# A change to a kernel

A Trainium2 kernel in raw Bass. Each change is traced through the code before it is run; then its result is given, and at the end why.

## The inputs

From the reference program:

~~~python
kernel_name = 'mk_decoder_preln_d1_seqx_r4_8e9115'
~~~

The reference program's inputs, by name, type and shape:

~~~text
x: float32 [2, 1024, 256]
ctx_1024: float32 [2, 77, 256]
L0_attn_Wc_down: float32 [256, 128]
L0_attn_Wq_up: float32 [128, 256]
L0_attn_Wkv_up: float32 [128, 32]
L0_attn_Wc_proj: float32 [256, 256]
L0_xattn_W_qkv: float32 [256, 768]
L0_xattn_b_qkv: float32 [768]
L0_xattn_W_out: float32 [256, 256]
L0_xattn_b_out: float32 [256]
L0_ffn_gate_w: float32 [14, 256]
L0_ffn_w1: float32 [14, 256, 512]
L0_ffn_b1: float32 [14, 512]
L0_ffn_w2: float32 [14, 512, 256]
L0_ffn_b2: float32 [14, 256]
~~~

## The kernel

This version passes the check below. Parts that the changes do not touch are left out, as marked.

~~~python
from contextlib import ExitStack
import concourse.bass as bass
from concourse import mybir
ALU = mybir.AluOpType
ACT = mybir.ActivationFunctionType
BF16 = mybir.dt.bfloat16
F16 = mybir.dt.float16
U32 = mybir.dt.uint32
I32 = mybir.dt.int32
F32 = mybir.dt.float32
AX_X = mybir.AxisListType.X
P = 128
EPS = 1e-5
CREDIT = 1
BIG = -1.0e30
UP = 64.0
SPLIT = 6
def decoder_layer(nc, x, ctx_in, w_down, w_qup, w_kvup, w_proj, w_qkv, b_qkv, w_out, b_out,
                  gate_w, w1, b1, w2, b2, out):
    B, T, D = x.shape
    S = ctx_in.shape[1]
    E, _, F = w1.shape
    HD = w_kvup.shape[1] // 2
    H = D // HD
    LAT = w_down.shape[1]
    C = D // P
    FC = F // P
    NT = T // P
    N = B * NT
    KQ = SPLIT * HD
    KM = KQ + 3
    HV = HD + 1
    HG = 4
    G = H // HG
    SCALE = float(HD) ** -0.5
    SP = 80
    NX = (2 * T * B + E * (P - 1)) // P
    NX += (NX + 1) % 2
    LEVELS = T * B // P
    WPE = C * F
    assert LAT == P and WPE == FC * D and KQ <= 96 and HG * P == 512 and S <= SP
    EARLY = 8
    ZERO = [(k, min(k + 2 * WPE // D, NX)) for k in range(0, NX, 2 * WPE // D)]
    with ExitStack() as stack:
        def sb(name, shape, dt=F32):
            return stack.enter_context(nc.sbuf_tensor(name, shape, dt))
        def sem(name):
            return stack.enter_context(nc.semaphore(name))
        ps = stack.enter_context(nc.psum_tensor("ps", [P, 8, 512], F32))
        def bank(k):
            return ps[:, k, :]
        X = sb("X", [P, N, D])
        WORDS = E * 2 * WPE
        BIGBUF = sb("BIGBUF", [P, WORDS])
# ... lines 55 to 70 left out
        QT = place([N, H, P], BF16)
        QF = place([NT, D + 2 * HD])
        QX = place([2, H, SPLIT, HD], BF16)
        qrest = place([H, HD])
        KX = place([NT, KQ + 16], BF16)
        KX2 = place([B, H, KQ + 16], BF16)[0:S]
        KV2 = place([B, 2 * D])[0:S]
        KT = place([B, T], BF16)
        LT = place([T])
# ... lines 80 to 84 left out
        XN = sb("XN", [P, NT, D])
        XT = sb("XT", [P, C, T])
        ARENA = sb("ARENA", [P, E * D])
        PR = ARENA[:, 0:3 * 2 * 512].rearrange("p (a u t) -> p a u t", a=3, u=2)
        YN = ARENA[:, 3 * 2 * 512:3 * 2 * 512 + 2 * D].rearrange("p (a d) -> p a d", a=2)
        b2all = ARENA[:].rearrange("p (e d) -> p e d", e=E)
        STG = [sb("STG", [P, 2 * WPE])[:], XN[:].rearrange("p n d -> p (n d)")]
        XN3 = sb("XN3", [P, N, D])
        taken[0] = 0
        CX = place([B, D], src=XN3)[0:S]
        CT = place([B, C, S], src=XN3)
# ... lines 96 to 99 left out
        VX = place([N, 32], src=XN3)
# ... lines 101 to 110 left out
        before = sb("before", [P, P], BF16)
# ... lines 112 to 118 left out
        KTBUF = sb("KTBUF", [P, 1, B * H * SP // 2])
# ... lines 120 to 124 left out
        MP = sb("MP", [P, 2, 3, H], BF16)
        MT = sb("MT", [3 * H, 2, P], BF16)
        rinv = sb("rinv", [P, 2, H])
        YF = XT[:, 0, :].rearrange("p (a t) -> p a t", a=2)
        YT = sb("YT", [P, 2, C, P])
# ... lines 130 to 154 left out
        earlier = sb("earlier", [P, E, E])
# ... lines 156 to 164 left out
        TE = sb("TE", [1, NX], I32)
        teh = sb("teh", [1, NX])
        TE3 = sb("TE3", [1, NX], I32)
        XG = XN[:, 0:2, :]
        X16 = XN[:, 2:4, :].rearrange("p a d -> p (a d)").bitcast(F16).rearrange("p (a h c t) -> p a h c t", a=2, h=2, c=C)
        YS = XN[:, 4:6, :]
        HF = XT[:, 0, :].rearrange("p (a f) -> p a f", a=2)
        H16 = XT[:, 1, :].bitcast(F16).rearrange("p (a h f) -> p a h f", a=2, h=2)
        RET = BIGBUF[:, 0:2 * N * D].rearrange("p (k n d) -> p k n d", k=2, n=N)
        FINAL = BIGBUF[:, 2 * N * D:3 * N * D].rearrange("p (n d) -> p n d", n=N)
        XS = nc.dram_tensor("sorted_in", (NX * P, D), F32, kind="Internal").ap()
        YD = nc.dram_tensor("sorted_out", (NX * P, D), F32, kind="Internal").ap()
        names = """w_loaded ctx_loaded consts zeros_set var_ready rstd_ready xn_ready xn_transposed
            xt_ready lat_done lat_ready qkv_done qf_ready qh_ready qm_ready qx_ready qx_transposed qt_ready kx_ready kx_transposed kt_ready
            cx_transposed ct_ready kv2_done kv2_ready kx2_ready kx2_transposed kt2_ready""".split()
        s = {k: sem(k) for k in names}
# ... lines 181 to 192 left out
        smallT, smallT_ready = sem("small_transposed"), sem("smallT_ready")
        v = {k: sem("x_" + k) for k in """var_ready rstd_ready xn_ready xn_transposed xt_ready q_done qf_ready qh_ready qm_ready qx_ready
            qx_transposed qt_ready smax_full smax_free mp_ready mt_full mt_ready st_full p_ready pv_done yf_ready yf_turned
            yn_ready yn_transposed yt_ready proj_done x2_ready""".split()}
        vrows = [sem("x_mrows_even"), sem("x_mrows_odd")]
        rt = {k: sem("r_" + k) for k in """var_ready rstd_ready xn_ready xn_transposed xt_ready lg_done lg_ready ex_ready
            hot_ready""".split()}
        zeros_ready, zeroed, b2_loaded = sem("zeros_ready"), sem("zeroed_loaded"), sem("b2_loaded")
# ... lines 201 to 213 left out
        LEAD = 2
        def max_tiles(i):
            keys = (i + 1) * P
            head = min(keys, 512)
            hb = 512 // head
            tiles = [(h, hb, 0, head, 0) for h in range(0, H, hb)]
            if keys > 512:
                hb = 512 // (keys - 512)
                tiles += [(h, hb, 512, keys - 512, 1) for h in range(0, H, hb)]
            return tiles
        def pairs(i):
            units = [(g, j) for j in range(i + 1) for g in range(G)]
            return [units[k:k + 2] for k in range(0, len(units), 2)]
        def schedule():
            order = []
            for n in range(min(LEAD, N)):
                order += [("max", n, k) for k in range(len(max_tiles(items[n][1])))] + [("mt", n, 0)]
            flat = [(n, p) for n in range(N) for p in range(len(pairs(items[n][1])))]
            order += [("st",) + flat[0]]
            for q, (n, p) in enumerate(flat):
                np_ = len(pairs(items[n][1]))
                maxima = []
                if n + LEAD < N:
                    m = [("max", n + LEAD, k) for k in range(len(max_tiles(items[n + LEAD][1])))]
                    maxima = m[len(m) * p // np_:len(m) * (p + 1) // np_]
                if n > 0 and p == 0:
# ... lines 240 to 256 left out
        order = schedule()
        ring = [o for o in order if o[0] in ("max", "mt")]
        ring_at = {o: k for k, o in enumerate(ring)}
        def maxima_to(r):
            return sum(o[0] == "max" for o in ring[:r + 1])
        def chunks(i):
            return 2 if (i + 1) * P > 512 else 1
# ... lines 264 to 269 left out
        def _(sp):
# ... lines 271 to 276 left out
            for n in range(N):
                sp.wait_ge(mt_ready, n + 1)
                b, i = items[n]
                for k in range(3):
                    sp.dma_start(QT[KQ + k:KQ + k + 1, b * NT + i, :, :],
                                 MT[k * H:(k + 1) * H, n % 2, :]).then_inc(mrows[n % 2], 16)
            sp.wait_ge(zeroed, 16 * len(ZERO))
# ... lines 284 to 289 left out
            with sp.Fori(0, B) as b:
                for i in range(NT):
                    sp.wait_ge(v["mt_ready"], CREDIT + b * NT + (i + 1))
                    for k in range(3):
                        sp.dma_start(QT[KQ + k:KQ + k + 1, bass.ds(b * NT + i, 1), :, :].rearrange("p n h t -> p (n h) t"),
                                     MT[k * H:(k + 1) * H, i % 2, :]).then_inc(vrows[i % 2], 16)
            for first_expert, done, turns in ((EARLY + 2, 2, (E - EARLY - 2) // 2), (0, E - EARLY, EARLY // 2)):
                with sp.Fori(0, turns) as u:
                    for a in range(2):
                        sp.wait_ge(w["hi_ready"], CREDIT + u * 2 + max(done + a - 1, 0))
                        sp.wait_ge(w["lo_ready"], CREDIT + u * 2 + max(done + a - 1, 0))
                        expert = bass.ds(u * 2 + (first_expert + a), 1)
                        sp.dma_start(STG[a][:, 0:WPE].rearrange("p (c f) -> p c f", c=C),
# ... lines 303 to 308 left out
            def load(u, c):
                if not isinstance(u, int) or u * 2 + c >= 2:
                    sp.wait_ge(e["xg_transposed"], CREDIT + u * 2 + (c - 1))
                sp.dma_start(XG[:, c % 2, :], XS[bass.ds((u * 2 + c) * P, P)]).then_inc(xg_loaded[c % 2], 16)
            def store(u, c):
                sp.wait_ge(e["y_ready"], CREDIT + u * 2 + (c + 1))
                sp.dma_start(YD[bass.ds((u * 2 + c) * P, P)], YS[:, c % 2, :]).then_inc(ys_stored[c % 2], 16)
# ... lines 316 to 332 left out
        def _(pool):
            chain = [0]
            def link(ins):
                chain[0] += 1
                ins.then_inc(pool_chain, 1)
                pool.wait_ge(pool_chain, chain[0])
            def stepper(b, base, per):
                local = [0]
                def step(ins):
                    local[0] += 1
                    assert local[0] <= per
                    ins.then_inc(pool_chain, 1)
                    pool.wait_ge(pool_chain, b * per + (base + local[0]))
                return step
# ... lines 347 to 390 left out
            def context_parts(b):
                pool.wait_ge(s["kv2_ready"], CREDIT + b + 1)
                k = KV2[:, b, 0:D].rearrange("p (h d) -> p h d", h=H)
                part = [KX2[:, b, :, q * HD:(q + 1) * HD] for q in range(SPLIT)]
                for q in (3, 5):
                    nc.gpsimd.tensor_copy(part[q], k)
                link(nc.gpsimd.tensor_copy(part[0], k))
                link(nc.gpsimd.tensor_tensor(krest2[:], k, part[0], ALU.subtract))
                nc.gpsimd.tensor_copy(part[4], krest2[:])
                link(nc.gpsimd.tensor_copy(part[1], krest2[:]))
                nc.gpsimd.tensor_copy(V2X[:, b, :, 0:HD], KV2[:, b, D:2 * D].rearrange("p (h d) -> p h d", h=H))
                nc.gpsimd.tensor_tensor(part[2], krest2[:], part[1], ALU.subtract).then_inc(s["kx2_ready"], 1)
            for n in range(N):
                if chunks(items[n][1]) == 1:
                    pool.wait_ge(smax_free, maxima_to(ring_at[("max", n, len(max_tiles(items[n][1])) - 1)]))
                else:
                    pool.wait_ge(nm_ready, sum(chunks(i) == 2 for _, i in items[:n + 1]))
# ... lines 408 to 432 left out
            with pool.Fori(0, B) as b:
                step = stepper(b, chain[0], 2 * NT)
                for i in range(NT):
                    pool.wait_ge(v["smax_free"], CREDIT + b * NT + (i + 1))
                    pool.wait_ge(v["mt_ready"], CREDIT + b * NT + max(i - 1, 0))
                    m = nm[:, i % 2, :]
                    pool.wait_ge(v["mp_ready"], CREDIT + b * NT + i)
# ... lines 440 to 444 left out
            chain[0] += B * 2 * NT
            pool.wait_ge(v["qt_ready"], CREDIT + N)
            for k in range(E - EARLY):
                pool.wait_ge(stg_loaded[k % 2], 32 * (k // 2 + 1))
# ... lines 449 to 468 left out
        def _(act):
            def apart(a):
                nc.scalar.copy(scratch_act[:, a:a + 1], ones_act[:])
            def first_parts(b, i, sems):
                act.wait_ge(sems["qx_transposed"], CREDIT + b * NT + max(i - 1, 0))
                nc.scalar.copy(QX[:, i % 2, :, 0:3, :],
                               bank(3 + i % 2)[:, 0:D].rearrange("p (h d) -> p h d", h=H).unsqueeze(2)
                               .to_broadcast([P, H, 3, HD])).then_inc(sems["qh_ready"], 1)
# ... lines 477 to 495 left out
            with act.Fori(0, B) as b:
                for i in range(NT):
                    act.wait_ge(s["xn_transposed"], CREDIT + b * NT + (i + 1))
                    act.wait_ge(s["lat_done"], CREDIT + b * 2)
                    nc.scalar.copy(XT[:, :, i * P:(i + 1) * P],
                                   bank(i % 2)[:, 0:C * P].rearrange("p (c t) -> p c t", c=C)).then_inc(s["xt_ready"], 1)
                    if i % 4 == 3:
                        g = i // 4
# ... lines 504 to 515 left out
            for kind, n, k in order:
# ... lines 517 to 522 left out
                elif kind == "st":
                    q = pair_at[(n, k)]
                    act.wait_ge(st_full, q + 1)
                    if q >= 3:
                        act.wait_ge(pv_done, q - 2)
                    nc.scalar.activation(PR[:, q % 3, :, :], ps[:, 2 * (q % 2):2 * (q % 2) + 2, :], ACT.Exp,
                                         scale=SCALE).then_inc(p_ready, 1)
                elif kind == "yf":
# ... lines 531 to 540 left out
            for b in range(B):
                act.wait_ge(s["kx2_transposed"], CREDIT + b + 1)
                nc.scalar.copy(KT2[0:KM, b, :, 0:S].rearrange("p (a h) s -> p a h s", a=2),
                               ps[:, 4 + 2 * b:6 + 2 * b, :].bitcast(BF16)[0:KM, :, 0:8 * SP].rearrange("p a (h s) -> p a h s", s=SP)[:, :, :, 0:S]
                               ).then_inc(s["kt2_ready"], 1)
            with act.Fori(0, B) as b:
                for i in range(NT):
                    act.wait_ge(v["xn_transposed"], CREDIT + b * NT + (i + 1))
                    act.wait_ge(v["q_done"], CREDIT + b * NT)
                    nc.scalar.copy(XT[:, :, i * P:(i + 1) * P],
                                   bank(i % 2)[:, 0:C * P].rearrange("p (c t) -> p c t", c=C)).then_inc(v["xt_ready"], 1)
                for i in range(NT):
                    act.wait_ge(v["q_done"], CREDIT + b * NT + (i + 1))
# ... lines 554 to 561 left out
            for i in range(N + 3):
                if i < N:
                    for q in (2 * i, 2 * i + 1):
# ... lines 565 to 567 left out
                        k = 4 + 2 * (q % 2)
                        nc.scalar.activation(PR[0:S, q % 3, :, :], ps[0:S, k:k + 2, :], ACT.Exp,
                                             scale=SCALE).then_inc(v["p_ready"], 1)
                if 1 <= i <= N:
# ... lines 572 to 583 left out
            for t in range(N):
# ... lines 585 to 587 left out
                nc.scalar.copy(XT[:, :, (t % NT) * P:(t % NT + 1) * P],
                               bank(t % 2)[:, 0:C * P].rearrange("p (c t) -> p c t", c=C)).then_inc(rt["xt_ready"], 1)
            act.wait_ge(rt["lg_ready"], CREDIT + 1)
            nc.scalar.activation(ex[:], lg[:], ACT.Exp).then_inc(rt["ex_ready"], 1)
# ... lines 592 to 598 left out
            def turn(u, c):
                act.wait_ge(e["xg_transposed"], CREDIT + u * 2 + (c + 1))
                if not isinstance(u, int) or u * 2 + c >= 2:
                    act.wait_ge(e["up_done"], CREDIT + u * 2 + (c - 1))
                nc.scalar.activation(X16[:, c % 2, 0, :, :], bank(c % 2)[:, 0:D].rearrange("p (c t) -> p c t", c=C), ACT.Copy,
                                     scale=UP).then_inc(e["xh_ready"], 1)
# ... lines 605 to 629 left out
        def _(dve):
            chain = [0]
            def link(ins):
                chain[0] += 1
                ins.then_inc(dve_chain, 1)
                dve.wait_ge(dve_chain, chain[0])
            def apart():
                nc.vector.memset(scratch[:], 0.0)
            nc.vector.memset(ones_act[:], 1.0)
            nc.vector.memset(STG[0], 0.0).then_inc(zeros_ready, 1)
            def middle_parts(b, i, sems):
                dve.wait_ge(sems["qh_ready"], CREDIT + b * NT + (i + 1))
                nc.vector.tensor_tensor(QX[:, i % 2, :, 3:5, :],
                                        QF[:, i, 0:D].rearrange("p (h d) -> p h d", h=H).unsqueeze(2).to_broadcast([P, H, 2, HD]),
                                        QX[:, i % 2, :, 0:2, :], ALU.subtract).then_inc(sems["qm_ready"], 1)
            dve.wait_ge(s["consts"], 1)
            dve.wait_ge(x_loaded[0], 16)
            LINKS = 5
            with dve.Fori(0, B) as b:
                local = [0]
                def step(ins):
                    local[0] += 1
                    ins.then_inc(dve_chain, 1)
                    dve.wait_ge(dve_chain, b * LINKS + local[0])
                for i in range(NT):
                    ins = nc.vector.bn_stats(stats[:, i, :], X[:, bass.ds(b * NT + i, 1), :])
                step(ins)
                apart()
                for i in range(NT):
                    ins = nc.vector.bn_aggr(mv[:, i, :], stats[:, i, :])
                step(ins)
                nc.vector.tensor_scalar(ve[:, :], mv[:, :, 1], EPS, None, ALU.add).then_inc(s["var_ready"], 1)
                dve.wait_ge(s["rstd_ready"], CREDIT + b + 1)
                for i in range(NT):
                    dve.wait_ge(s["xn_transposed"], CREDIT + b * NT)
                    nc.vector.tensor_scalar(XN[:, i:i + 1, :], X[:, bass.ds(b * NT + i, 1), :], mv[:, i, 0:1], rstd[:, i:i + 1],
                                            ALU.subtract, ALU.mult).then_inc(s["xn_ready"], 1)
                middle_parts(b, 0, s)
                for i in range(NT):
                    if i + 1 < NT:
                        middle_parts(b, i + 1, s)
                    if i == NT - 2:
                        dve.wait_ge(s["qf_ready"], CREDIT + b * NT + NT)
                        dve.wait_ge(s["kx_transposed"], CREDIT + b)
                        k = QF[:, :, D:D + HD]
                        part = [KX[:, :, r * HD:(r + 1) * HD] for r in range(SPLIT)]
                        for r in (3, 5):
                            nc.vector.tensor_copy(part[r], k)
                        step(nc.vector.tensor_copy(part[0], k))
                        step(nc.vector.tensor_tensor(krest[:], k, part[0], ALU.subtract))
                        nc.vector.tensor_copy(part[4], krest[:])
                        step(nc.vector.tensor_copy(part[1], krest[:]))
                        nc.vector.tensor_copy(VX[:, bass.ds(b * NT, NT), 0:HD], QF[:, :, D + HD:D + 2 * HD])
                        nc.vector.tensor_tensor(part[2], krest[:], part[1], ALU.subtract).then_inc(s["kx_ready"], 1)
                    dve.wait_ge(s["qx_transposed"], CREDIT + b * NT + (i + 1))
                    nc.vector.tensor_copy(QT[0:KQ, bass.ds(b * NT + i, 1), :, :],
                                          ps[:, 6:8, :].bitcast(BF16)[0:KQ].rearrange("p a (h t) -> p (a h) t", t=P)
                                          ).then_inc(s["qt_ready"], 1)
                assert local[0] == LINKS
                dve.wait_ge(x_loaded[1], 16)
                dve.wait_ge(s["kx_transposed"], CREDIT + b + 1)
                nc.vector.tensor_copy(KT[0:KM, bass.ds(b, 1), :], bank(5).bitcast(BF16)[0:KM, :]).then_inc(s["kt_ready"], 1)
            chain[0] = B * LINKS
            for kind, n, k in order:
                b, i = items[n]
                if kind == "max":
                    h0, nh, s0, ns, c = max_tiles(i)[k]
                    r = ring_at[(kind, n, k)]
                    dve.wait_ge(smax_full, r + 1)
                    if k == 0 and n >= 2:
                        dve.wait_ge(mp_ready, n - 1)
                    two = chunks(i) == 2
                    last = k == len(max_tiles(i)) - 1
                    dst = nmx[:, n % 2, c, h0:h0 + nh] if two else nm[:, n % 2, h0:h0 + nh]
                    ins = nc.vector.tensor_reduce(dst, bank(4 + r % 2)[:, 0:nh * ns].rearrange("p (h s) -> p h s", h=nh),
                                                  AX_X, ALU.max, negate=True)
                    ins.then_inc(smax_free, 1)
                    if last and two:
                        dve.wait_ge(smax_free, maxima_to(r))
                        nc.vector.tensor_tensor(nm[:, n % 2, :], nmx[:, n % 2, 0, :], nmx[:, n % 2, 1, :],
                                                ALU.min).then_inc(nm_ready, 1)
                elif kind == "ytr":
                    y = bank(6 + n % 2).rearrange("p (a g v) -> p a g v", a=HG, g=G)
                    dve.wait_ge(yf_turned, n + 1)
                    if n >= 2:
                        dve.wait_ge(yn_transposed, n - 1)
                    ri = rinv[:, n % 2, :].rearrange("p (a g) -> p a g", a=HG)
                    link(nc.vector.reciprocal(ri, y[:, :, :, HD]))
                    nc.vector.tensor_tensor(YN[:, n % 2, :].rearrange("p (g a d) -> p a g d", g=G, a=HG), y[:, :, :, 0:HD],
                                            ri.unsqueeze(3).to_broadcast([P, HG, G, HD]), ALU.mult).then_inc(yn_ready, 1)
                elif kind == "proj":
                    t = b * NT + i
                    dve.wait_ge(proj_done, n + 1)
                    nc.vector.tensor_tensor(X[:, t, :], X[:, t, :], bank(6 + n % 2)[:, D:2 * D],
                                            ALU.add).then_inc(x1_ready, 1)
            def stepper(b, base, per):
                local = [0]
                def step(ins):
                    local[0] += 1
                    assert local[0] <= per
                    ins.then_inc(dve_chain, 1)
                    dve.wait_ge(dve_chain, b * per + (base + local[0]))
                return step
            def norm(b, step, sems, before, to):
                if True:
                    for i in range(NT):
                        ins = nc.vector.bn_stats(stats[:, i, :], X[:, bass.ds(b * NT + i, 1), :])
                    step(ins)
                    apart()
                    for i in range(NT):
                        ins = nc.vector.bn_aggr(mv[:, i, :], stats[:, i, :])
                    step(ins)
                    nc.vector.tensor_scalar(ve[:, :], mv[:, :, 1], EPS, None, ALU.add).then_inc(sems["var_ready"], 1)
                    dve.wait_ge(sems["rstd_ready"], CREDIT + b + 1)
                    dve.wait_ge(before[0], CREDIT + before[1])
                    for i in range(NT):
                        nc.vector.tensor_scalar(to(b, i), X[:, bass.ds(b * NT + i, 1), :], mv[:, i, 0:1],
                                                rstd[:, i:i + 1], ALU.subtract, ALU.mult).then_inc(sems["xn_ready"], 1)
            dve.wait_ge(x1_ready, N)
            with dve.Fori(0, B) as b:
                norm(b, stepper(b, chain[0], 2), v, (v["xn_transposed"], b * NT), lambda b, i: XN[:, i:i + 1, :])
                middle_parts(b, 0, v)
                for i in range(NT):
                    if i + 1 < NT:
                        middle_parts(b, i + 1, v)
                    dve.wait_ge(v["qx_transposed"], CREDIT + b * NT + (i + 1))
                    nc.vector.tensor_copy(QT[0:KQ, bass.ds(b * NT + i, 1), :, :],
                                          ps[:, 6:8, :].bitcast(BF16)[0:KQ].rearrange("p a (h t) -> p (a h) t", t=P)
                                          ).then_inc(v["qt_ready"], 1)
            chain[0] += B * 2
            with dve.Fori(0, B) as b:
                for i in range(NT):
                    dve.wait_ge(v["smax_full"], CREDIT + b * NT + (i + 1))
                    dve.wait_ge(v["mp_ready"], CREDIT + b * NT + max(i - 1, 0))
                    nc.vector.tensor_reduce(nm[:, i % 2, 0:12].rearrange("p (a h) -> p a h", a=2),
                                            ps[:, 3 * (i % 2):3 * (i % 2) + 2, 0:6 * S].rearrange("p a (h s) -> p a h s", s=S),
                                            AX_X, ALU.max, negate=True)
                    nc.vector.tensor_reduce(nm[:, i % 2, 12:16], bank(3 * (i % 2) + 2)[:, 0:4 * S].rearrange("p (h s) -> p h s", s=S),
                                            AX_X, ALU.max, negate=True).then_inc(v["smax_free"], 1)
            def variances(b):
                for t in range(b * NT, (b + 1) * NT):
                    ins = nc.vector.bn_aggr(mv3[:, t, :], stats3[:, t, :])
                link(ins)
                row = slice(b * NT, (b + 1) * NT)
                nc.vector.tensor_scalar(ve3[:, row], mv3[:, row, 1], EPS, None, ALU.add).then_inc(rt["var_ready"], 1)
            for i in range(N + 4):
                if i < N:
                    nc.vector.tensor_tensor(X[:, i, :], X[:, i, :], bout[:], ALU.add)
                if 2 <= i <= N + 1:
                    t = i - 2
                    y = bank(t % 4).rearrange("p (a g v) -> p a g v", a=HG, g=G)
                    dve.wait_ge(v["yf_turned"], CREDIT + t + 1)
                    if t >= 2:
                        dve.wait_ge(v["yn_transposed"], CREDIT + t - 1)
                    ri = rinv[:, t % 2, :].rearrange("p (a g) -> p a g", a=HG)
                    link(nc.vector.reciprocal(ri, y[:, :, :, HD]))
                    nc.vector.tensor_tensor(YN[:, t % 2, :].rearrange("p (a g d) -> p a g d", g=G, a=HG), y[:, :, :, 0:HD],
                                            ri.unsqueeze(3).to_broadcast([P, HG, G, HD]), ALU.mult).then_inc(v["yn_ready"], 1)
                if i % 2 == 0 and 4 <= i < 4 + 2 * (E - EARLY):
                    k = (i - 4) // 2
                    dve.wait_ge(w["hi_ready"], CREDIT + k + 1)
                    nc.vector.scalar_tensor_tensor(out=W16[:, EARLY + k, :, 1, :], in0=STG[k % 2].rearrange("p (m x) -> p m x", m=2),
                                                   scalar=UP, in1=W16[:, EARLY + k, :, 0, :], op0=ALU.mult,
                                                   op1=ALU.subtract).then_inc(w["lo_ready"], 1)
                if i >= 4:
                    t = i - 4
                    dve.wait_ge(v["proj_done"], CREDIT + t + 1)
# ... lines 797 to 813 left out
            def wide(a):
                return a.unsqueeze(2).to_broadcast([P, N, E])
            l3 = bank(2)[:, 0:N * E].rearrange("p (n e) -> p n e", e=E)
            dve.wait_ge(rt["lg_done"], CREDIT + N)
            link(nc.vector.tensor_reduce(lmax[:], l3, AX_X, ALU.max))
            nc.vector.tensor_tensor(lg[:], l3, wide(lmax[:]), ALU.subtract).then_inc(rt["lg_ready"], 1)
            dve.wait_ge(rt["ex_ready"], CREDIT + 1)
# ... lines 821 to 823 left out
            for t in range(N):
                ins = nc.vector.max(top[:, t, :], pr[:, t, :])
            link(ins)
            for t in range(N):
# ... lines 828 to 830 left out
            link(nc.vector.tensor_tensor(wsum[:], top[:, :, 0], top[:, :, 1], ALU.add))
            link(nc.vector.tensor_scalar(wsum[:], wsum[:], 1e-10, None, ALU.max))
            link(nc.vector.reciprocal(lsum[:], wsum[:]))
            nc.vector.tensor_tensor(wts[:], top[:, :, 0:2], lsum[:].unsqueeze(2).to_broadcast([P, N, 2]), ALU.mult)
# ... lines 835 to 873 left out
            def turn(u, c):
                dve.wait_ge(e["xh_ready"], CREDIT + u * 2 + (c + 1))
                nc.vector.scalar_tensor_tensor(out=X16[:, c % 2, 1, :, :], in0=bank(c % 2)[:, 0:D].rearrange("p (c t) -> p c t", c=C),
                                               scalar=UP, in1=X16[:, c % 2, 0, :, :], op0=ALU.mult,
                                               op1=ALU.subtract).then_inc(e["xl_ready"], 1)
            def hidden(u, c):
                dve.wait_ge(e["hh_ready"], CREDIT + u * 2 + (c + 1))
                nc.vector.scalar_tensor_tensor(out=H16[:, c % 2, 1, :], in0=HF[:, c % 2, :], scalar=UP, in1=H16[:, c % 2, 0, :],
                                               op0=ALU.mult, op1=ALU.subtract).then_inc(e["hl_ready"], 1)
            def give(u, c):
                ex_ = dve.value_load(TE[0:1, bass.ds(u * 2 + c, 1)], min_val=0, max_val=E - 1)
                dve.wait_ge(e["down_done"], CREDIT + u * 2 + (c + 1))
                if not isinstance(u, int) or u * 2 + c >= 2:
                    dve.wait_ge(ys_stored[c % 2], CREDIT + u * 16 + 16 * (c // 2))
                nc.vector.scalar_tensor_tensor(out=YS[:, c % 2:c % 2 + 1, :], in0=bank(4 + c % 2)[:, 0:D].unsqueeze(1),
                                               scalar=1.0 / (UP * UP), in1=b2all[:, bass.ds(ex_, 1), :],
                                               op0=ALU.mult, op1=ALU.add).then_inc(e["y_ready"], 1)
# ... lines 891 to 897 left out
                    turn(u, c + 1)
                    hidden(u, c)
                    give(u, c - 1)
            turn(0, NX - 1)
            hidden(0, NX - 2)
            give(0, NX - 3)
            hidden(0, NX - 1)
            give(0, NX - 2)
            give(0, NX - 1)
            for g in range(4):
                dve.wait_ge(returned[g], 16 * 2 * (N // 4))
                group = slice(g * (N // 4), (g + 1) * (N // 4))
                for k, into in ((0, XN3), (1, FINAL)):
                    for n in range(N)[group]:
                        ins = nc.vector.scalar_tensor_tensor(out=FINAL[:, n, :], in0=RET[:, k, n, :], scalar=wts[:, n, k:k + 1],
                                                             in1=into[:, n, :], op0=ALU.mult, op1=ALU.add)
                    link(ins)
                link(nc.vector.tensor_scalar(FINAL[:, group, :], FINAL[:, group, :], 100.0, -100.0, ALU.min, ALU.max))
                nc.vector.tensor_tensor(FINAL[:, group, :], FINAL[:, group, :], X[:, group, :], ALU.add).then_inc(fin_ready, 1)
        @block.tensor
        def _(pe):
            mm, tr = nc.tensor.matmul, nc.tensor.transpose
            pe.wait_ge(s["consts"], 1)
            pe.wait_ge(s["ctx_loaded"], 32)
            pe.wait_ge(s_small, 96)
            for b in range(B):
                for c in range(C):
                    tr(bank(0)[:, (b * C + c) * S:(b * C + c + 1) * S], CX[:, b, c * P:(c + 1) * P], ident[0:S, 0:S])
            for c in range(C):
                ins = tr(bank(1)[:, c * E:(c + 1) * E], gaterow[:, c * P:(c + 1) * P], ident[0:E, 0:E])
            for c in range(FC):
                ins = tr(bank(1)[:, (C + c) * E:(C + c + 1) * E], b1row[:, c * P:(c + 1) * P], ident[0:E, 0:E])
            ins.then_inc(s["cx_transposed"], 1)
            pe.wait_ge(s["w_loaded"], 64)
            pe.wait_ge(s["ct_ready"], CREDIT + 3)
            with pe.Fori(0, B) as b:
                for i in range(NT):
                    pe.wait_ge(s["xn_ready"], CREDIT + b * NT + (i + 1))
                    pe.wait_ge(s["xt_ready"], CREDIT + b * NT + max(i - 1, 0))
                    for c in range(C):
                        ins = tr(bank(i % 2)[:, c * P:(c + 1) * P], XN[:, i, c * P:(c + 1) * P], ident[:])
                    ins.then_inc(s["xn_transposed"], 1)
                    if i % 4 == 3:
                        g = i // 4
                        pe.wait_ge(s["xt_ready"], CREDIT + b * NT + (i + 1))
                        pe.wait_ge(s["lat_ready"], CREDIT + b * 2 + g)
                        for c in range(C):
                            ins = mm(bank(2), wdown[:, c, :], XT[:, c, g * 512:(g + 1) * 512], start=c == 0, stop=c == C - 1)
                        ins.then_inc(s["lat_done"], 1)
                for i in range(NT + 1):
                    if i < NT:
                        pe.wait_ge(s["lat_ready"], CREDIT + b * 2 + (i // 4 + 1))
                        pe.wait_ge(s["qh_ready"], CREDIT + b * NT + max(i - 1, 0))
                        mm(bank(3 + i % 2)[:, 0:D + 2 * HD], LT[:, i * P:(i + 1) * P], wqkvup[:], start=True,
                           stop=True).then_inc(s["qkv_done"], 1)
                    if i >= 1:
                        t = i - 1
                        pe.wait_ge(s["qx_ready"], CREDIT + b * NT + (t + 1))
                        pe.wait_ge(s["qt_ready"], CREDIT + b * NT + t)
                        for h in range(H):
                            ins = tr(bank(6 + h // 8).bitcast(BF16)[0:KQ, (h % 8) * P:(h % 8 + 1) * P],
                                     QX[:, t % 2, h, :, :].rearrange("p r d -> p (r d)"), identb[:])
                        ins.then_inc(s["qx_transposed"], 1)
                pe.wait_ge(s["kx_ready"], CREDIT + b + 1)
                pe.wait_ge(s["kt_ready"], CREDIT + b)
                for i in range(NT):
                    ins = tr(bank(5).bitcast(BF16)[0:KM, i * P:(i + 1) * P], KX[:, i, 0:KM], identb[:])
                ins.then_inc(s["kx_transposed"], 1)
            for b in range(B):
                mm(bank(b)[0:S, :], ones1[0:1, 0:S], bqkv[0:1, D:3 * D], start=True, stop=False)
                for c in range(C):
                    ins = mm(bank(b)[0:S, :], CT[:, b, c, :], wqkv[:, c, D:3 * D], start=False, stop=c == C - 1)
                ins.then_inc(s["kv2_done"], 1)
            pe.wait_ge(s["kv2_ready"], CREDIT + B)
            pe.wait_ge(s["qt_ready"], CREDIT + N)
            pe.wait_ge(s["kt_ready"], CREDIT + B)
            pe.wait_ge(s["qh_ready"], CREDIT + N)
            for kind, n, k in order:
                b, i = items[n]
                t = b * NT + i
                r = ring_at.get((kind, n, k))
                if r is not None and r >= 2:
                    prev = ring[r - 2]
                    if prev[0] == "max":
                        pe.wait_ge(smax_free, maxima_to(r - 2))
                    else:
                        pe.wait_ge(mt_ready, prev[1] + 1)
                if kind == "max":
                    h0, nh, s0, ns, c = max_tiles(i)[k]
                    diag = s0 + ns == (i + 1) * P
                    for a in range(nh):
                        ins = mm(bank(4 + r % 2)[:, a * ns:(a + 1) * ns], QT[0:KQ, t, h0 + a, :], KT[0:KQ, b, s0:s0 + ns],
                                 start=a == 0, stop=not diag and a == nh - 1, skip_group_check=True)
                        if diag:
                            ins = mm(bank(4 + r % 2)[:, (a + 1) * ns - P:(a + 1) * ns], identb[:], mask_ts[:],
                                     start=False, stop=a == nh - 1, skip_group_check=True)
                    ins.then_inc(smax_full, 1)
                elif kind == "mt":
                    pe.wait_ge(mp_ready, n + 1)
                    tr(bank(4 + r % 2).bitcast(BF16)[0:3 * H, 0:P], MP[:, n % 2, :, :].rearrange("p k h -> p (k h)"),
                       identb[:]).then_inc(smax_full, 1)
                elif kind == "st":
                    q = pair_at[(n, k)]
                    if k == 0:
                        pe.wait_ge(mrows[n % 2], 48 * (n // 2 + 1))
                    if q >= 2:
                        pe.wait_ge(p_ready, q - 1)
                    for u, (g, j) in enumerate(pairs(i)[k]):
                        o = bank(2 * (q % 2) + u)
                        ins = mm(o, KT[0:KM, b, j * P:(j + 1) * P], QT[0:KM, t, g * HG:(g + 1) * HG, :],
                                 start=True, stop=j < i)
                        if j == i:
                            ins = mm(o, identb[:], mask_st[:].unsqueeze(1).to_broadcast([P, HG, P]), start=False, stop=True)
                    ins.then_inc(st_full, 1)
                elif kind == "pv":
                    q = pair_at[(n, k)]
                    pe.wait_ge(p_ready, q + 1)
                    if k == 0 and n >= 2:
                        pe.wait_ge(x1_ready, n - 1)
                    for u, (g, j) in enumerate(pairs(i)[k]):
                        ins = mm(bank(6 + n % 2)[32 * g:32 * g + 32, :], VX[:, b * NT + j, :], PR[:, q % 3, u, :],
                                 start=j == 0, stop=j == i)
                    ins.then_inc(pv_done, 1)
                elif kind == "ytr":
                    pe.wait_ge(yf_ready, n + 1)
                    for a in range(HG):
                        ins = tr(bank(6 + n % 2)[:, a * P:(a + 1) * P], YF[:, n % 2, a * P:(a + 1) * P], ident[:])
                    ins.then_inc(yf_turned, 1)
                elif kind == "yt":
                    pe.wait_ge(yn_ready, n + 1)
                    for c in range(C):
                        ins = tr(bank(6 + n % 2)[:, c * P:(c + 1) * P], YN[:, n % 2, c * P:(c + 1) * P], ident[:])
                    ins.then_inc(yn_transposed, 1)
                elif kind == "proj":
                    pe.wait_ge(yt_ready, n + 1)
                    for c in range(C):
                        ins = mm(bank(6 + n % 2)[:, D:2 * D], YT[:, n % 2, c, :], wproj[:, c, :], start=c == 0, stop=c == C - 1)
                    ins.then_inc(proj_done, 1)
            pe.wait_ge(x1_ready, N)
            pe.wait_ge(p_ready, len(pair_at))
            for b in range(B):
                pe.wait_ge(s["kx2_ready"], CREDIT + b + 1)
                for h in range(H):
                    ins = tr(bank(4 + 2 * b + h // 8).bitcast(BF16)[0:KM, (h % 8) * SP:(h % 8) * SP + S],
                             KX2[:, b, h, 0:KM], identb[0:S, 0:S])
                ins.then_inc(s["kx2_transposed"], 1)
            with pe.Fori(0, B) as b:
                for i in range(NT):
                    pe.wait_ge(v["xn_ready"], CREDIT + b * NT + (i + 1))
                    pe.wait_ge(v["xt_ready"], CREDIT + b * NT + max(i - 1, 0))
                    for c in range(C):
                        ins = tr(bank(i % 2)[:, c * P:(c + 1) * P], XN[:, i, c * P:(c + 1) * P], ident[:])
                    ins.then_inc(v["xn_transposed"], 1)
                for i in range(NT + 1):
                    if i < NT:
                        pe.wait_ge(v["xt_ready"], CREDIT + b * NT + (i + 1))
                        pe.wait_ge(v["qh_ready"], CREDIT + b * NT + max(i - 1, 0))
                        mm(bank(3 + i % 2)[:, 0:D], ones1[0:1, :], bqkv[0:1, 0:D], start=True, stop=False)
                        for c in range(C):
                            ins = mm(bank(3 + i % 2)[:, 0:D], XT[:, c, i * P:(i + 1) * P], wqkv[:, c, 0:D], start=False,
                                     stop=c == C - 1)
                        ins.then_inc(v["q_done"], 1)
                    if i >= 1:
                        t = i - 1
                        pe.wait_ge(v["qx_ready"], CREDIT + b * NT + (t + 1))
                        pe.wait_ge(v["qt_ready"], CREDIT + b * NT + t)
                        for h in range(H):
                            ins = tr(bank(6 + h // 8).bitcast(BF16)[0:KQ, (h % 8) * P:(h % 8 + 1) * P],
                                     QX[:, t % 2, h, :, :].rearrange("p r d -> p (r d)"), identb[:])
                        ins.then_inc(v["qx_transposed"], 1)
            pe.wait_ge(v["xt_ready"], CREDIT + N)
            pe.wait_ge(v["qh_ready"], CREDIT + N)
            with pe.Fori(0, B) as b:
                for i in range(NT + 2):
                    if i < NT:
                        pe.wait_ge(v["qt_ready"], CREDIT + b * NT + (i + 1))
                        pe.wait_ge(v["smax_free"], CREDIT + b * NT + max(i - 1, 0))
                        for h in range(H):
                            ins = mm(bank(3 * (i % 2) + h // 6)[:, (h % 6) * S:(h % 6 + 1) * S],
                                     QT[0:KQ, bass.ds(b * NT + i, 1), h, :].rearrange("p n t -> p (n t)"),
                                     KT2[0:KQ, bass.ds(b, 1), h, 0:S].rearrange("p n t -> p (n t)"), start=h % 6 == 0,
                                     stop=h % 6 == 5 or h == H - 1, skip_group_check=True)
                        ins.then_inc(v["smax_full"], 1)
                    if i >= 2:
                        t = i - 2
                        pe.wait_ge(v["mp_ready"], CREDIT + b * NT + (t + 1))
                        pe.wait_ge(v["mt_ready"], CREDIT + b * NT + max(t - 1, 0))
                        mm(bank(6 + t % 2)[0:3 * H, 0:P], MP[:, t % 2, :, :].rearrange("p k h -> p (k h)"),
                           identb[:], start=True, stop=True).then_inc(v["mt_full"], 1)
            pe.wait_ge(v["mt_ready"], CREDIT + N)
            pe.wait_ge(v["smax_free"], CREDIT + N)
            for i in range(N + 4):
                if i < N:
                    b = i // NT
                    pe.wait_ge(vrows[i % 2], CREDIT + 48 * (i // 2 + 1))
                    for q in (2 * i, 2 * i + 1):
                        if q >= 2:
                            pe.wait_ge(v["p_ready"], CREDIT + q - 1)
                        for a in range(8):
                            h = (q % 2) * 8 + a
                            ins = mm(bank(4 + 2 * (q % 2) + a // 4)[0:S, (a % 4) * P:(a % 4 + 1) * P], KT2[0:KM, b, h, 0:S],
                                     QT[0:KM, i, h, :], start=a % 4 == 0, stop=a % 4 == 3, skip_group_check=True)
                        ins.then_inc(v["st_full"], 1)
                if 1 <= i <= N:
                    t = i - 1
                    b = t // NT
                    if t >= 4:
                        pe.wait_ge(v["x2_ready"], CREDIT + t - 3)
                    for q in (2 * t, 2 * t + 1):
                        pe.wait_ge(v["p_ready"], CREDIT + q + 1)
# ... lines 1108 to 1114 left out
                if 2 <= i <= N + 1:
                    t = i - 2
                    pe.wait_ge(v["yf_ready"], CREDIT + t + 1)
                    for a in range(HG):
                        ins = tr(bank(t % 4)[:, a * P:(a + 1) * P], YF[:, t % 2, a * P:(a + 1) * P], ident[:])
                    ins.then_inc(v["yf_turned"], 1)
                if 3 <= i <= N + 2:
                    t = i - 3
                    pe.wait_ge(v["yn_ready"], CREDIT + t + 1)
                    for c in range(C):
                        ins = tr(bank(t % 4)[:, c * P:(c + 1) * P], YN[:, t % 2, c * P:(c + 1) * P], ident[:])
                    ins.then_inc(v["yn_transposed"], 1)
                if i >= 4:
# ... lines 1128 to 1133 left out
            for i in range(N + 1):
                if i < N:
                    pe.wait_ge(rt["xn_ready"], CREDIT + i + 1)
                    if i >= 2:
                        pe.wait_ge(rt["xt_ready"], CREDIT + i - 1)
                    for c in range(C):
                        ins = tr(bank(i % 2)[:, c * P:(c + 1) * P], XN3[:, i, c * P:(c + 1) * P], ident[:])
                    ins.then_inc(rt["xn_transposed"], 1)
                if i >= 1:
                    t = i - 1
                    pe.wait_ge(rt["xt_ready"], CREDIT + t + 1)
                    for c in range(C):
                        ins = mm(bank(2)[:, t * E:(t + 1) * E], XT[:, c, (t % NT) * P:(t % NT + 1) * P], gateT[:, c, :],
# ... lines 1147 to 1157 left out
            def turn(u, c):
                pe.wait_ge(xg_loaded[c % 2], u * 16 + 16 * (c // 2 + 1))
                if not isinstance(u, int) or u * 2 + c >= 2:
                    pe.wait_ge(e["xl_ready"], CREDIT + u * 2 + (c - 1))
                for k in range(C):
                    ins = tr(bank(c % 2)[:, k * P:(k + 1) * P], XG[:, c % 2, k * P:(k + 1) * P], ident[:])
                ins.then_inc(e["xg_transposed"], 1)
            PARTS = ((0, 0), (0, 1), (1, 0))
            def experts(u, c):
                x3 = pe.value_load(TE3[0:1, bass.ds(u * 2 + c, 1)], min_val=0, max_val=E ** 3 - 1)
                return [x3 % E, (x3 // E) % E, x3 // (E * E)]
            def hidden(u, c, ex_):
                pe.wait_ge(e["xl_ready"], CREDIT + u * 2 + (c + 1))
                if not isinstance(u, int) or u * 2 + c >= 2:
                    pe.wait_ge(e["act_ready"], CREDIT + u * 2 + (c - 1))
                for f in range(FC):
                    for q, (a, b) in enumerate(PARTS):
                        for k in range(C):
                            ins = mm(bank(2 + c % 2)[:, f * P:(f + 1) * P],
                                     W16[:, bass.ds(ex_, 1), 0, a, k * F + f * P:k * F + (f + 1) * P].rearrange("p e x -> p (e x)"),
                                     X16[:, c % 2, b, k, :], start=f == 0 and q == 0 and k == 0,
                                     stop=q == 2 and k == C - 1, skip_group_check=True)
                ins.then_inc(e["up_done"], 1)
            def give(u, c, ex_):
                pe.wait_ge(e["hl_ready"], CREDIT + u * 2 + (c + 1))
                if not isinstance(u, int) or u * 2 + c >= 2:
                    pe.wait_ge(e["y_ready"], CREDIT + u * 2 + (c - 1))
                for f in range(FC):
                    for q, (a, b) in enumerate(PARTS):
                        ins = mm(bank(4 + c % 2)[:, 0:D], H16[:, c % 2, a, f * P:(f + 1) * P],
                                 W16[:, bass.ds(ex_, 1), 1, b, f * D:(f + 1) * D].rearrange("p e x -> p (e x)"),
                                 start=f == 0 and q == 0, stop=f == FC - 1 and q == 2)
                ins.then_inc(e["down_done"], 1)
# ... lines 1191 to 1208 left out
_INS = ['x', 'ctx_1024', 'L0_attn_Wc_down', 'L0_attn_Wq_up', 'L0_attn_Wkv_up', 'L0_attn_Wc_proj', 'L0_xattn_W_qkv',
        'L0_xattn_b_qkv', 'L0_xattn_W_out', 'L0_xattn_b_out', 'L0_ffn_gate_w', 'L0_ffn_w1', 'L0_ffn_b1', 'L0_ffn_w2',
        'L0_ffn_b2']
_OUTS = [((2, 1024, 256), 'float32')]
def kernel(**inputs):
# ... lines 1214 to 1219 left out
    for name in _INS:
        a = _np.ascontiguousarray(inputs[name])
        arrays[f"in_{name}_dram"] = a
        args.append(nc.dram_tensor(f"in_{name}_dram", a.shape, _mybir.dt.from_np(a.dtype), kind="ExternalInput").ap())
    for i, (shape, dtype) in enumerate(_OUTS):
        dt = _mybir.dt.from_np(_np.dtype(dtype))
        args.append(nc.dram_tensor(f"out_{i}_dram", shape, dt, kind="ExternalOutput").ap())
# ... lines 1227 to 1231 left out
~~~

## The check

Each version is built for the chip and then run in the instruction-level simulator with its race detector on. The run must end, and the outputs must be finite and agree with the reference within bounds. A version can fail by a data race, a semaphore race, a deadlock, NaN or inf, wrong values, a read of memory that it has not written, or a refusal by the build. The simulator fills memory that was never written with NaN and refuses most reads of bytes that still belong to an earlier tile. The race detector takes semaphore waits and drains, with what follows from them, as order. Queue order serves between TensorE's matmuls and transposes, except in the row-tile case below; on another engine it does not order a compute instruction's write after an earlier compute instruction's read, whatever the distance. It also counts as data races, when nothing orders them, two engines on one PSUM bank and 32-partition quadrant, reads included; two matmuls from different row tiles of one tiling mode into one bank and quadrant; and two Pool instructions in which different Q7 cores both read or both write the same 16 partitions, the cores being counted from each operand's start partition. A wait on an engine's compute instruction covers its earlier compute instructions. Most reads of SBUF or PSUM bytes last written under another tensor's name are refused, padding included.

## Change 1, to the kernel above

~~~diff
--- before.py
+++ after.py
@@ -683,7 +683,7 @@
                         nc.vector.tensor_tensor(part[2], krest[:], part[1], ALU.subtract).then_inc(s["kx_ready"], 1)
                     dve.wait_ge(s["qx_transposed"], CREDIT + b * NT + (i + 1))
                     nc.vector.tensor_copy(QT[0:KQ, bass.ds(b * NT + i, 1), :, :],
-                                          ps[:, 6:8, :].bitcast(BF16)[0:KQ].rearrange("p a (h t) -> p (a h) t", t=P)
+                                          ps[:, (6, 0)[i % 2]:(8, 2)[i % 2], :].bitcast(BF16)[0:KQ].rearrange("p a (h t) -> p (a h) t", t=P)
                                           ).then_inc(s["qt_ready"], 1)
                 assert local[0] == LINKS
                 dve.wait_ge(x_loaded[1], 16)
@@ -754,7 +754,7 @@
                         middle_parts(b, i + 1, v)
                     dve.wait_ge(v["qx_transposed"], CREDIT + b * NT + (i + 1))
                     nc.vector.tensor_copy(QT[0:KQ, bass.ds(b * NT + i, 1), :, :],
-                                          ps[:, 6:8, :].bitcast(BF16)[0:KQ].rearrange("p a (h t) -> p (a h) t", t=P)
+                                          ps[:, (6, 0)[i % 2]:(8, 2)[i % 2], :].bitcast(BF16)[0:KQ].rearrange("p a (h t) -> p (a h) t", t=P)
                                           ).then_inc(v["qt_ready"], 1)
             chain[0] += B * 2
             with dve.Fori(0, B) as b:
@@ -934,6 +934,8 @@
                 for i in range(NT):
                     pe.wait_ge(s["xn_ready"], CREDIT + b * NT + (i + 1))
                     pe.wait_ge(s["xt_ready"], CREDIT + b * NT + max(i - 1, 0))
+                    if i == 0:
+                        pe.wait_ge(s["qt_ready"], CREDIT + b * NT)
                     for c in range(C):
                         ins = tr(bank(i % 2)[:, c * P:(c + 1) * P], XN[:, i, c * P:(c + 1) * P], ident[:])
                     ins.then_inc(s["xn_transposed"], 1)
@@ -953,9 +955,11 @@
                     if i >= 1:
                         t = i - 1
                         pe.wait_ge(s["qx_ready"], CREDIT + b * NT + (t + 1))
-                        pe.wait_ge(s["qt_ready"], CREDIT + b * NT + t)
+                        pe.wait_ge(s["qt_ready"], CREDIT + b * NT + max(t - 1, 0))
+                        if t == 1:
+                            pe.wait_ge(s["xt_ready"], CREDIT + b * NT + NT)
                         for h in range(H):
-                            ins = tr(bank(6 + h // 8).bitcast(BF16)[0:KQ, (h % 8) * P:(h % 8 + 1) * P],
+                            ins = tr(bank((6, 0)[t % 2] + h // 8).bitcast(BF16)[0:KQ, (h % 8) * P:(h % 8 + 1) * P],
                                      QX[:, t % 2, h, :, :].rearrange("p r d -> p (r d)"), identb[:])
                         ins.then_inc(s["qx_transposed"], 1)
                 pe.wait_ge(s["kx_ready"], CREDIT + b + 1)
@@ -963,13 +967,13 @@
                 for i in range(NT):
                     ins = tr(bank(5).bitcast(BF16)[0:KM, i * P:(i + 1) * P], KX[:, i, 0:KM], identb[:])
                 ins.then_inc(s["kx_transposed"], 1)
+            pe.wait_ge(s["qt_ready"], CREDIT + N)
             for b in range(B):
                 mm(bank(b)[0:S, :], ones1[0:1, 0:S], bqkv[0:1, D:3 * D], start=True, stop=False)
                 for c in range(C):
                     ins = mm(bank(b)[0:S, :], CT[:, b, c, :], wqkv[:, c, D:3 * D], start=False, stop=c == C - 1)
                 ins.then_inc(s["kv2_done"], 1)
             pe.wait_ge(s["kv2_ready"], CREDIT + B)
-            pe.wait_ge(s["qt_ready"], CREDIT + N)
             pe.wait_ge(s["kt_ready"], CREDIT + B)
             pe.wait_ge(s["qh_ready"], CREDIT + N)
             for kind, n, k in order:
@@ -1045,6 +1049,8 @@
                 for i in range(NT):
                     pe.wait_ge(v["xn_ready"], CREDIT + b * NT + (i + 1))
                     pe.wait_ge(v["xt_ready"], CREDIT + b * NT + max(i - 1, 0))
+                    if i == 0:
+                        pe.wait_ge(v["qt_ready"], CREDIT + b * NT)
                     for c in range(C):
                         ins = tr(bank(i % 2)[:, c * P:(c + 1) * P], XN[:, i, c * P:(c + 1) * P], ident[:])
                     ins.then_inc(v["xn_transposed"], 1)
@@ -1060,9 +1066,11 @@
                     if i >= 1:
                         t = i - 1
                         pe.wait_ge(v["qx_ready"], CREDIT + b * NT + (t + 1))
-                        pe.wait_ge(v["qt_ready"], CREDIT + b * NT + t)
+                        pe.wait_ge(v["qt_ready"], CREDIT + b * NT + max(t - 1, 0))
+                        if t == 1:
+                            pe.wait_ge(v["xt_ready"], CREDIT + b * NT + NT)
                         for h in range(H):
-                            ins = tr(bank(6 + h // 8).bitcast(BF16)[0:KQ, (h % 8) * P:(h % 8 + 1) * P],
+                            ins = tr(bank((6, 0)[t % 2] + h // 8).bitcast(BF16)[0:KQ, (h % 8) * P:(h % 8 + 1) * P],
                                      QX[:, t % 2, h, :, :].rearrange("p r d -> p (r d)"), identb[:])
                         ins.then_inc(v["qx_transposed"], 1)
             pe.wait_ge(v["xt_ready"], CREDIT + N)
~~~

### Trace

1. The hunks, in order.
   - DVE, self-attention loop: the `QT` copy for tile `i` reads banks 6-7 when `i` is even and banks 0-1 when odd.
   - DVE, cross-attention loop: the same alteration.
   - PE, first `Fori`: before the XN transposes of each batch, a wait on `s["qt_ready"]` at `CREDIT + b * NT`.
   - PE, same loop: the `qt_ready` wait before the QX transposes drops from `t` to `max(t - 1, 0)`; at `t == 1` a wait on `s["xt_ready"]` for the whole batch; the output goes to banks 6-7 or 0-1 by `t % 2`.
   - PE, after that loop: `pe.wait_ge(s["qt_ready"], CREDIT + N)` moves ahead of the kv2 matmuls.
   - PE, second `Fori`: the same two alterations with `v[...]`.

2. Numbers: the output shape gives B=2, T=1024, D=256, so NT=8 and N=16. The HG, G and `KQ <= 96` relations, with `mm` for h in 0..15, fit H=16, HD=16, KQ=96. One half of the heads takes 8 * 128 bf16 = 2048 bytes, exactly one bank. Banks 0 and 1 hold `h // 8` = 0 and 1. On the DVE side, `ps[:, 0:2, :]` with the bf16 view and `(a h)` gives 16 heads of 128, matching the `QT` destination. `i` is a Python int, so the tuple index is legal. PSUM to SBUF on VectorE is allowed.

3. Does the relaxed wait protect each bank pair inside the first loop?
   - b=0: t=0 writes 6-7 after `CREDIT + 0`. t=1 writes 0-1 after `CREDIT + 0`. t=2 writes 6-7 after `CREDIT + 1`, so tile 0 was copied out. t=7 writes 0-1 after `CREDIT + 6`, so tiles 0..5 are out, including tile 5, the last user of 0-1.
   - b=1: t=0 waits for `CREDIT + 8`, so all of batch 0 is out.
   - The pairing holds.

4. Can the t=1 transposes collide with ScalarE reading banks 0-1 for `XT`? ScalarE copies `bank(i % 2)` and increments `xt_ready` once per tile. `if t == 1: pe.wait_ge(s["xt_ready"], CREDIT + b * NT + NT)` asks for all 8 copies of the batch. Those copies come from transposes PE has already issued, so no cycle arises, and the reads have ended.

5. Next batch: XN transposes at i=0 write bank 0, and at i=1 bank 1. The last DVE read of banks 0-1 in batch 0 is tile 7, increment number 8. The new wait at b=1 is `CREDIT + 8`, which covers it. Could it hang? DVE's copy of tile 7 needs `qx_transposed` at 8, already issued by PE in batch 0; its `kx_ready` work sits at i == NT-2 = 6 and waits on `qf_ready` and on `kx_transposed` at `CREDIT + b`, the previous batch. DVE gets through.

6. QX double buffering: does running PE ahead by one let a QX slot be overwritten early? `first_parts` waits on `qx_transposed` at `i - 1` before writing `QX[:, i % 2]`, so the slot's earlier transpose is done. Writers depend on `qx_transposed`, not on `qt_ready`; the middle parts follow `qh_ready`. The last part's writer (Pool) is in left-out lines; the change does not touch it or its `qx_ready` increment.

7. After the first loop, `mm(bank(b)[0:S, :], ...)` writes banks 0 and 1. Tile 15 was last in 0-1. The moved `s["qt_ready"], CREDIT + N` = CREDIT + 16 stands before these matmuls, so that read has ended. DVE's tile-15 copy waits only on transposes already issued, so the moved wait cannot block forever. `start=True` opens the matmul group anew after the bf16 transposes. This side is complete.

8. Cross-attention loop, entry: v-section XN transposes at b=0 write banks 0-1 after `p_ready` at `len(pair_at)`, which covers the exponentials that read banks 0-3. Bank 6 at t=0 follows the `v["xt_ready"]` wait; ScalarE's `KT2` copies from banks 4-7 are earlier on its queue and so covered. t=1 has its `v["xt_ready"]` wait. b=1 has `v["qt_ready"]` at CREDIT + 8. The interior matches step 3.

9. Cross-attention loop, exit. The last transposes are b=1, t=7 (tile 15), into banks 0-1, issued after `v["qt_ready"] >= CREDIT + 8 + 6`. At that point tiles 0..13 are known to be out. DVE then waits `v["qx_transposed"]` at CREDIT + 16 and reads `ps[:, 0:2, :]` on partitions 0-95, making increment 16 of `v["qt_ready"]`.
   PE goes on: `pe.wait_ge(v["xt_ready"], CREDIT + N)` and `pe.wait_ge(v["qh_ready"], CREDIT + N)`. Both are ScalarE increments; `qh_ready` 16 precedes the tile-15 transposes. Neither says anything of DVE's copy.
   Next, in the score loop at b=0, i=0: `pe.wait_ge(v["qt_ready"], CREDIT + b * NT + (i + 1))` = CREDIT + 1, met long ago; `pe.wait_ge(v["smax_free"], CREDIT + b * NT + max(i - 1, 0))` = CREDIT + 0, met at the start.
   Then `mm(bank(3 * (i % 2) + h // 6)[...])` writes bank 0 for h=0..5, bank 1 for h=6..11 and bank 2 for the rest. Output partitions are the 128 columns of the `QT` slice, all four quadrants.

10. Is there any other order between DVE's tile-15 read of banks 0-1 and these matmuls? `smax_free` increments come from DVE only after its copies, but the first that PE demands (value 1) is at i=2. `mp_ready` and `mt_ready` are demanded only for i >= 2. No wait on `qt_ready` at CREDIT + 16 lies on this path; the first loop's equivalent, moved in the diff, has no counterpart here. Previously the read was in banks 6-7, which this loop first writes at i=2 after `mp_ready`, which derives from a DVE reduction later on DVE's queue than the copies. Moving odd tiles to 0-1 loses that cover.

11. Timing: the tile-15 transposes complete, DVE starts its two-bank copy, and PE immediately writes bank 0 with all its waits met. So TensorE writes and VectorE reads one bank and quadrant, unordered, and the bytes overlap as well. The Trainium skill's PSUM page says that two engines on one bank and quadrant at once raise a collision, with colliding reads mostly wrong; the detector counts this as a data race. Tile 15's `QT` could also take score values, but the race stands first.

12. Weighing: bank pairing inside both loops, both batch entries and the first loop's exit are closed by printed waits. The second loop's exit is open, with CREDIT + 1 demanded where CREDIT + 16 is needed, and the missing order does not depend on a particular schedule. No deadlock or build refusal shows. The forecast is a data race on PSUM banks 0-1 between the `QT` copy of tile 15 and the first cross-attention score matmuls.

Verdict before the run: it fails with a data race (chance of passing: 4 in 100).

### Result

The version failed with a data race.

~~~text
PsumBankConflict: PSUM bank conflict (core 0): DVE READ(ps) and the earlier PE WRITE(ps) both use PSUM bank 0, partitions 0-31, and nothing orders them: the earlier instruction is PE instruction #2140 and engine DVE is only synchronized with PE instructions through #2136.
Prior Instruction I-7246 :  PE Matmult out=[dt.float32@ps_set+231:[[4096, 128], [1, 77]]] in=[dt.bfloat16@KTBUF_set:R[PE_tmp_7238][[2560, 96], [1, 77]], dt.bfloat16@BIGBUF_set:R[PE_tmp_7244][[57344, 96], [1, 128]]] start_tensor_calc=False stop_tensor_calc=False tile_size=(128, 128) tile_position=(0, 0) 
Current Instruction I-3884 : DVE TensorCopy out=[dt.bfloat16@BIGBUF_set:R[DVE_tmp_3889][[57344, 96], [1, 2048]]] in=[dt.bfloat16@ps_set:[[8192, 96], [1, 2048]]]  update:S[x_qt_ready]++1
~~~

## Trying a fix

Steps 9 and 10 found this. PE #2140 writes 77 columns at `ps` offset 231 = 3 * 77, the h=3 score matmul; DVE's two-bank read with `x_qt_ready` is the odd-tile `QT` copy, ordered only through #2136. PE needs `CREDIT + N` on `v["qt_ready"]` at the exit.

~~~diff
--- before.py
+++ after.py
@@ -1075,4 +1075,5 @@
                         ins.then_inc(v["qx_transposed"], 1)
             pe.wait_ge(v["xt_ready"], CREDIT + N)
+            pe.wait_ge(v["qt_ready"], CREDIT + N)
             pe.wait_ge(v["qh_ready"], CREDIT + N)
             with pe.Fori(0, B) as b:
~~~

The wait puts all 16 `QT` copies before the first score matmul, so the reads of banks 0-1 have ended. The sixteenth copy needs only transposes that PE has already issued, so no cycle arises, and the alternation inside both loops stays. The first loop already has its exit wait. The remaining risk is a second conflict in left-out lines that this one hid; the printed entries and exits look closed. Chance of passing: 93 in 100.

The patched version passed the check.

The pass confirms that the missing exit wait was the fault, and no second conflict showed in the simulator; the patched version was not run on a chip. The patch cures it: tile 15's copy is the last, so `CREDIT + N` is the count needed. It gives up any overlap of that copy with the first score matmuls and keeps the bank alternation. The hunks passed together, so none is proven alone.

## Why change 1 failed

The rule is from the Trainium skill's PSUM page: two engines need an order for each bank and quadrant. A wait for an early tile's count does not give it for the last read. Before the change the copies read banks 6-7, which the score loop first writes at i=2, after a `v["smax_free"]` count from a later DVE reduction. A chip would be exposed too (not run).

The trace in hindsight. Steps 9 and 10 decided it, and they hold: they follow the tile-15 copy out of the second loop to PE waits that do not cover it.

Step 6 rests on left-out lines for the last writer of `QX`, as it says; naming Pool is a guess. Step 5's "DVE gets through" leans on unprinted `qf_ready` increments, and step 10's `mp_ready` link is partly unprinted. The printed `smax_free` wait at i=2 gives the same cover. The patched version's pass does not name that writer, but settles step 5's doubt for the simulator: both batch entries, the first loop's exit and the bank pairing hold there.

To carry over. When a PSUM read is moved to other banks, check that another engine's next write to those banks, in the quadrants read, is ordered after the last read from them, and not merely after an early tile's.
